# A change to a kernel

A Trainium2 kernel in Tile. Each change is traced through the code before it is run; then its result is given, and at the end why.

## The inputs

The reference program's inputs, by name, type and shape:

~~~text
L0_attn_x: float32 [4, 1024, 256]
L0_attn_Wqkvg: float32 [1024, 256]
L0_attn_bqkvg: float32 [1024]
L0_attn_wave_frequency: float32 [16]
L0_attn_wave_damping: float32 [16]
L0_attn_wave_phase: float32 [16]
L0_attn_field_coupling: float32 [16, 16]
L0_attn_Wout: float32 [256, 256]
L0_attn_bout: float32 [256]
L0_ffn_w_gate: float32 [704, 256]
L0_ffn_w_up: float32 [704, 256]
L0_ffn_w_down: float32 [256, 704]
L1_attn_w_qkv: float32 [256, 768]
L1_attn_w_out: float32 [256, 256]
L1_attn_b_out: float32 [256]
L1_ffn_Wr: float32 [256, 8]
L1_ffn_Wg: float32 [8, 256, 512]
L1_ffn_Wu: float32 [8, 256, 512]
L1_ffn_Wd: float32 [8, 512, 256]
L1_ffn_Sg: float32 [256, 512]
L1_ffn_Su: float32 [256, 512]
L1_ffn_Sd: float32 [512, 256]
~~~

## The kernel

This version passes the check below. Parts that the changes do not touch are left out, as marked.

~~~python
from contextlib import ExitStack
import concourse.bass as bass
import concourse.tile as tile
from concourse import mybir
from concourse.masks import make_identity
F32 = mybir.dt.float32
FR = mybir.dt.float32r
BF = mybir.dt.bfloat16
I32 = mybir.dt.int32
U32 = mybir.dt.uint32
AF = mybir.ActivationFunctionType
ALU = mybir.AluOpType
AX = mybir.AxisListType
PSUM = bass.MemoryType.PSUM
DRAM = bass.MemoryType.DRAM
P = 128
T = 4096
NB = 4
NS = 1024
D = 256
H = 16
HD = 16
G = 512
I = 704
NE = 8
ED = 512
TWO_PI = 6.283185307179586
PI = 3.141592653589793
def _split_2pi():
    import numpy as np
    c1 = np.float32(6.28125)
    c2 = np.float32(TWO_PI - 6.28125)
    c2 = np.frombuffer((np.frombuffer(c2.tobytes(), np.uint32) & np.uint32(0xFFFFF000)).tobytes(), np.float32)[0]
    c3 = np.float32(TWO_PI - float(c1) - float(c2))
    return float(c1), float(c2), float(c3)
class Net:
    def __init__(self, tc, ctx, a, out):
        self.tc, self.nc, self.a, self.out = tc, tc.nc, a, out
        self.ctx = ctx
        self.const = ctx.enter_context(tc.tile_pool(name="const", bufs=1))
        self.dram = ctx.enter_context(tc.tile_pool(name="dram", bufs=1, space=DRAM))
        self.ps = None
        self.n = 0
    def nm(self, s):
        self.n += 1
        return f"{s}_{self.n}"
    def mm(self, dt=F32):
        return self.ps.tile([P, 512], dt, tag="mm", name=self.nm("mm"))
    def mm3(self, out, wh, wl, xh, xl, first, last):
        nc = self.nc
        nc.tensor.matmul(out, wh, xh, start=first, stop=False)
        nc.tensor.matmul(out, wl, xh, start=False, stop=False)
        nc.tensor.matmul(out, wh, xl, start=False, stop=last)
    def split(self, hi, lo, src, he="act", le="dve"):
        nc = self.nc
        if he == "act":
            nc.scalar.activation(hi, src, AF.Copy)
        elif he == "dve":
            nc.vector.tensor_copy(hi, src)
        eng = nc.vector if le == "dve" else nc.gpsimd
        eng.tensor_tensor(lo, src, hi.bitcast(F32), ALU.subtract)
    def setup(self):
        nc = self.nc
        c = self.const
        self.ident = c.tile([P, P], F32, name="ident")
        make_identity(nc, self.ident)
        self.mhalf = c.tile([P, 8], F32, name="mhalf")
        nc.gpsimd.memset(self.mhalf, -0.5)
    def load_split(self, pool, ap, shape, name, le="dve", stage=None):
        nc = self.nc
        hi = pool.tile(shape, FR, name=name + "h")
        lo = pool.tile(shape, FR, name=name + "l")
        raw = stage.tile(shape, F32, tag="st_" + name, name=name + "r")
        nc.gpsimd.dma_start(out=hi, in_=ap)
        nc.sync.dma_start(out=raw, in_=ap)
        eng = nc.vector if le == "dve" else nc.gpsimd
        eng.tensor_tensor(lo, raw, hi.bitcast(F32), ALU.subtract)
        return hi, lo
    def layernorm(self, pool, xs, sums, n, dst=None):
        nc = self.nc
        t = lambda tag: pool.tile([P, n], F32, tag=tag, bufs=2, name=self.nm(tag))
        nm, ss, rs, nb = t("ln_nm"), t("ln_ss"), t("ln_rs"), t("ln_nb")
        nc.gpsimd.tensor_scalar(nm, sums, -1.0 / D, 1.0, ALU.mult, ALU.mult)
        for j in range(n):
            jk = pool.tile([P, D], BF, tag="ln_jk", bufs=2, name=self.nm("ln_jk"))
# ... lines 86 to 92 left out
    def resid(self, x, ps, sums, j, scale=1.0):
        self.nc.vector.scalar_tensor_tensor(x, ps, scale, x, ALU.mult, ALU.add, accum_out=sums[:, j : j + 1])
    def wave_tables(self, wp):
# ... lines 96 to 98 left out
        MAGIC = 1.5 * 2.0**23
        with self.tc.tile_pool(name="wt", bufs=1) as w:
            par = w.tile([P, 3], F32, name="par")
            nc.sync.dma_start(out=par, in_=a["wavepar"])
            ti = w.tile([P, 64], I32, name="ti")
            nc.gpsimd.iota(ti, pattern=[[1, 64]], base=0, channel_multiplier=64)
            nc.vector.tensor_scalar(ti, ti, 511, None, ALU.bitwise_and)
            tf = w.tile([P, 64], F32, name="tf")
            nc.vector.tensor_copy(tf, ti)
            om = par[:, 0:1]
            omh = w.tile([P, 1], F32, name="omh")
            oml = w.tile([P, 1], F32, name="oml")
            nc.vector.tensor_scalar(omh.bitcast(U32), om.bitcast(U32), 0xFFFFF000, None, ALU.bitwise_and)
            nc.vector.tensor_tensor(oml, om, omh, ALU.subtract)
            def t(name):
                return w.tile([P, 64], F32, name=name)
# ... lines 115 to 117 left out
            def rounded(dst, src):
                nc.vector.tensor_scalar(dst, src, 1.0 / TWO_PI, MAGIC, ALU.mult, ALU.add)
                nc.vector.tensor_scalar(dst, dst, MAGIC, None, ALU.subtract)
            def reduce2pi(dst, src):
                nc.vector.scalar_tensor_tensor(dst, n, -C1, src, ALU.mult, ALU.add)
                nc.vector.scalar_tensor_tensor(dst, n, -C2, dst, ALU.mult, ALU.add)
                nc.vector.scalar_tensor_tensor(dst, n, -C3, dst, ALU.mult, ALU.add)
# ... lines 125 to 129 left out
            for nm, src, shift in (("cw", r, PI / 2), ("sw", r, 0.0), ("cp", rb, PI / 2), ("sp", rb, 0.0)):
# ... lines 131 to 136 left out
                nc.scalar.activation(o, x, AF.Sin)
                outs.append(o)
            scr = self.dram.tile([4, 16, 512], F32, name="tabs")
            for i, o in enumerate(outs):
                nc.sync.dma_start(out=scr[i].rearrange("h (j u) -> (h j) u", u=64), in_=o)
            for i, nm in enumerate(("cw", "sw", "cp", "sp")):
                for cc in range(2):
                    tb = wp.tile([P, 512], F32, name=f"tab_{nm}{cc}")
                    for h in range(8):
                        nc.sync.dma_start(
                            out=tb[h * 16 : (h + 1) * 16, :],
                            in_=scr[i, cc * 8 + h : cc * 8 + h + 1, :].to_broadcast([16, 512]),
                        )
                    tabs[nm, cc] = tb
            ed = w.tile([P, 1], F32, name="ed")
            nc.scalar.activation(ed, par[:, 1:2], AF.Exp)
            nc.vector.tensor_scalar(ed, ed, 1.0, None, ALU.add)
            aq = w.tile([P, 1], F32, name="aq")
            nc.vector.reciprocal(aq, ed)
            lna = w.tile([P, 1], F32, name="lna")
# ... lines 157 to 161 left out
            sm = w.tile([P, 1], F32, name="sm")
            nc.vector.tensor_reduce(sm, ka, AX.X, ALU.add, apply_absolute_value=True)
            rsel = w.tile([P, 16], F32, name="rsel")
# ... lines 165 to 169 left out
            nrm = w.tile([16, 1], F32, name="nrm")
            nc.vector.tensor_scalar(nrm, pn[:16, :1], 1e-8, None, ALU.max)
            rn = w.tile([16, 1], F32, name="rn")
            nc.vector.reciprocal(rn, nrm)
            fc = w.tile([16, 16], F32, name="fc")
            nc.sync.dma_start(out=fc, in_=a["field_coupling"])
            mx = w.tile([16, 1], F32, name="mx")
            nc.vector.tensor_reduce(mx, fc, AX.X, ALU.max, negate=True)
            ef = w.tile([16, 16], F32, name="ef")
            es = w.tile([16, 1], F32, name="es")
            nc.scalar.activation(ef, fc, AF.Exp, bias=mx, accum_out=es)
            ei = w.tile([16, 1], F32, name="ei")
# ... lines 182 to 185 left out
            ct = w.tile([16, 16], F32, name="ct")
            nc.vector.tensor_scalar(ct, pt[:16, :16], rn, 0.5, ALU.mult, ALU.mult)
            esel = w.tile([16, 256], F32, name="esel")
# ... lines 189 to 191 left out
            dm = w.tile([P, 16], I32, name="dm")
            nc.gpsimd.iota(dm, pattern=[[-1, 16]], base=16, channel_multiplier=1)
            nc.vector.tensor_scalar(dm, dm, 15, None, ALU.bitwise_and)
            dmf = w.tile([P, 16], F32, name="dmf")
# ... lines 196 to 198 left out
            for kc in range(2):
                pm = self.mm()
                nc.tensor.matmul(pm[:, :16], esel[:, kc * P : (kc + 1) * P], ct, start=True, stop=True)
                m16 = w.tile([P, 16], F32, name=f"m16_{kc}")
                nc.vector.tensor_copy(m16, pm[:, :16])
                m = w.tile([P, 256], F32, name=f"m_{kc}")
# ... lines 205 to 210 left out
                mh = wp.tile([P, 256], FR, name=f"cmh{kc}")
                ml = wp.tile([P, 256], FR, name=f"cml{kc}")
                self.split(mh, ml, m, he="dve")
                self.cmh.append(mh)
                self.cml.append(ml)
            dpar = w.tile([P, 2], F32, name="dpar")
            nc.sync.dma_start(out=dpar, in_=a["damp2"])
            self.av = wp.tile([P, 2], F32, name="av")
            e2 = w.tile([P, 2], F32, name="e2")
# ... lines 220 to 223 left out
    def attn0_setup(self, wp):
        nc, a = self.nc, self.a
        with self.tc.tile_pool(name="a0st", bufs=1) as st:
            self.wqh, self.wql = self.load_split(wp, a["WqkvgT"].rearrange("(c p) m -> p c m", p=P), [P, 2, 1024], "wq", stage=st)
            self.woh, self.wol = self.load_split(wp, a["WoutT"].rearrange("(c p) m -> p c m", p=P), [P, 2, 256], "wo", stage=st)
            self.bq = wp.tile([P, 8], F32, name="bq")
            nc.sync.dma_start(out=self.bq, in_=a["bq2"])
            self.bgh = wp.tile([P, 2], F32, name="bgh")
            nc.vector.tensor_scalar(self.bgh, self.bq[:, 6:8], 0.5, None, ALU.mult)
            self.bo = wp.tile([P, 256], F32, name="bo")
            nc.sync.dma_start(out=self.bo, in_=a["bout"].to_broadcast([P, 256]))
            self.wave_tables(wp)
    def attn0(self, b, wk, X):
# ... lines 237 to 241 left out
        for blk in (1, 0):
            t0 = b * NS + blk * 512
            xh = wk.tile([P, 2, 512], FR, tag="xh", bufs=1, name=self.nm("xh"))
            xl = wk.tile([P, 2, 512], FR, tag="xl", bufs=1, name=self.nm("xl"))
            src = a["xT"][:, t0 : t0 + 512].rearrange("(c p) t -> p c t", p=P)
            nc.gpsimd.dma_start(out=xh, in_=src)
            for kc in range(2):
                xr = wk.tile([P, 512], F32, tag="t", bufs=9, name=self.nm("xr"))
                nc.sync.dma_start(out=xr, in_=src[:, kc, :])
                nc.gpsimd.tensor_tensor(xl[:, kc, :], xr, xh[:, kc, :].bitcast(F32), ALU.subtract)
            def proj(m):
# ... lines 253 to 264 left out
            def elu1(m, tag):
                ps = proj(m)
                e = wk.tile([P, 512], F32, tag="t", bufs=9, name=self.nm("e"))
                r = wk.tile([P, 512], F32, tag="t", bufs=9, name=self.nm("r"))
                nc.scalar.activation(e, ps, AF.Exp, bias=self.bq[:, m : m + 1])
                nc.scalar.activation(r, ps, AF.Relu, bias=self.bq[:, m : m + 1])
                f = wk.tile([P, 512], F32, tag="t", bufs=9, name=self.nm(tag))
                nc.vector.scalar_tensor_tensor(f, e, 1.0, r, ALU.min, ALU.add)
                return f
            for c in range(2):
                kf = elu1(2 + c, "kf")
                pv = proj(4 + c)
                dep = wk.tile([P, 512], F32, tag="t", bufs=9, name=self.nm("dep"))
                if blk == 1:
                    s = wk.tile([P, 1], F32, tag=f"sb{c}", name=self.nm("sb"))
                    nc.vector.scalar_tensor_tensor(dep, pv, self.bq[:, 4 + c : 5 + c], kf, ALU.add, ALU.mult, accum_out=s)
                    sb[c] = s
                else:
# ... lines 283 to 285 left out
                    for nm, e2 in (("cw", nc.vector), ("sw", nc.gpsimd)):
                        mt = wk.tile([P, 512], F32, tag="t", bufs=9, name=self.nm("mod"))
# ... lines 288 to 290 left out
                    for nm, om, e2 in (("cw", "cp", nc.vector), ("sw", "sp", nc.gpsimd)):
                        sc = wk.tile([P, 512], F32, tag="t", bufs=9, name=self.nm("scan"))
# ... lines 293 to 295 left out
                        dt = wk.tile([P, 512], F32, tag="t", bufs=9, name=self.nm("dem"))
                        e2.tensor_tensor(dt, sc, self.tabs[om, c], ALU.mult)
                        dem[nm] = dt
                    cv = wk.tile([P, 512], F32, tag="t", bufs=9, name=self.nm("cv"))
                    nc.vector.tensor_tensor(cv, dem["cw"], dem["sw"], ALU.add)
                    ch = wk.tile([P, 512], FR, tag=f"ch{c}", bufs=1, name=self.nm("ch"))
                    cl = wk.tile([P, 512], FR, tag=f"cl{c}", bufs=1, name=self.nm("cl"))
                    self.split(ch, cl, cv)
                    sb["h", c], sb["l", c] = ch, cl
            for c in range(2):
                qf = elu1(c, "qf")
                pg = proj(6 + c)
                tg = wk.tile([P, 512], F32, tag="t", bufs=9, name=self.nm("tg"))
                nc.scalar.activation(tg, pg, AF.Tanh, bias=self.bgh[:, c : c + 1], scale=0.5)
                q = wk.tile([P, 512], F32, tag="qg", bufs=5, name=self.nm("qg"))
                nc.vector.scalar_tensor_tensor(q, tg, 1.0, qf, ALU.add, ALU.mult)
                qg[blk, c] = q
        for mc in range(2):
# ... lines 314 to 324 left out
            fc = wk.tile([P, 1], F32, tag=f"fc{mc}", name=self.nm("fc"))
            nc.vector.tensor_copy(fc, pf[:, 510:511])
            o = wk.tile([P, 512], F32, tag="t", bufs=9, name=self.nm("o"))
            nc.vector.tensor_tensor(o[:, :511], pf[:, :511], qg[0, mc][:, :511], ALU.mult)
            nc.vector.tensor_tensor(o[:, 511:512], fc, qg[0, mc][:, 511:512], ALU.mult)
            o1 = wk.tile([P, 512], F32, tag="t", bufs=9, name=self.nm("o"))
            nc.vector.tensor_scalar(o1, qg[1, mc], fc, None, ALU.mult)
            for blk, ot in ((0, o), (1, o1)):
                hh = wk.tile([P, 512], FR, tag=f"oh{mc}", bufs=1, name=self.nm("oh"))
                ll = wk.tile([P, 512], FR, tag=f"ol{mc}", bufs=1, name=self.nm("ol"))
                self.split(hh, ll, ot)
                oh[blk, mc], ol[blk, mc] = hh, ll
        for half in range(2):
            t0 = b * NS + half * 512
            c0 = t0 // P
            nc.sync.dma_start(out=X[:, c0 : c0 + 4, :], in_=a["xN"][t0 : t0 + 512, :].rearrange("(j p) d -> p j d", p=P))
            res = []
            sums = wk.tile([P, 4], F32, tag="sums", bufs=2, name=self.nm("sums"))
            for j in range(4):
# ... lines 344 to 357 left out
                self.resid(x, po[:, :256], sums, j)
                res.append(x)
            self.layernorm(wk, res, sums, 4)
    def quant(self, pool, src, shape, tag, bufs=2, xn_eng="dve", out_eng="dve", m_eng="act"):
# ... lines 362 to 368 left out
        am = pool.tile([P, nb], F32, tag="am" + tag, bufs=bufs, name=self.nm("am"))
        nc.vector.tensor_reduce(am, v(src), AX.X, ALU.max, apply_absolute_value=True)
        ns = pool.tile([P, nb], F32, tag="ns" + tag, bufs=bufs, name=self.nm("ns"))
        nc.vector.tensor_scalar(ns, am, -1.0 / 6.0, -1e-12, ALU.mult, ALU.min)
        r = pool.tile([P, nb], F32, tag="rr" + tag, bufs=bufs, name=self.nm("rr"))
        nc.vector.reciprocal(r, ns)
        mxn = 704 if tag == "h" else n
        xn = pool.tile([P, mxn], F32, tag="xn" + tag, bufs=bufs, name=self.nm("xn"))
# ... lines 377 to 380 left out
        else:
            r2 = pool.tile([P, nb], F32, tag="r2" + tag, bufs=bufs, name=self.nm("r2"))
            nc.gpsimd.tensor_scalar(r2, r, shrink, 1.0, ALU.mult, ALU.mult)
            nc.gpsimd.tensor_tensor(v(xn), v(src), bc(r2), ALU.mult)
        m = pool.tile([P, mxn], F32, tag="qm" + tag, bufs=bufs, name=self.nm("qm"))
# ... lines 386 to 399 left out
    def ffn_setup(self, wp, st):
        nc, a = self.nc, self.a
        self.c0n = self.const.tile([P, 1], F32, name="c0n")
        nc.gpsimd.memset(self.c0n, -1.5 * 2.0**22)
        self.wgh = wp.tile([P, 2, 2, 704], FR, name="wgh")
        self.wgl = wp.tile([P, 2, 2, 704], FR, name="wgl")
        self.wdh = wp.tile([P, 6, 256], FR, name="wdh")
        self.wdl = wp.tile([P, 6, 256], FR, name="wdl")
        nc.vector.memset(self.wdh[0:64, 5, :].bitcast(F32), 0.0)
        nc.vector.memset(self.wdl[0:64, 5, :].bitcast(F32), 0.0)
        for gi, nm in enumerate(("wg", "wu")):
            for part in range(3):
                wt = st.tile([P, 704], F32, tag="h", bufs=2, name=self.nm("w"))
                w = wt[:, 0:512].rearrange("p (j k) -> p j k", k=256)
                if part < 2:
                    nc.sync.dma_start(out=w, in_=a[nm][part * 256 : (part + 1) * 256, :].rearrange("(j p) k -> p j k", p=P))
                else:
                    nc.sync.dma_start(out=w[:, 0, :], in_=a[nm][512:640, :])
                    nc.sync.dma_start(out=w[:, 1, :], in_=a[nm][576:704, :])
                w = self.quant(st, wt[:, 0:512], [512], "h").rearrange("p (j k) -> p j k", k=256)
                for kc in range(2):
# ... lines 421 to 429 left out
        for rt in range(2):
            w = st.tile([P, 704], F32, tag="h", bufs=2, name=self.nm("wd"))
            nc.sync.dma_start(out=w, in_=a["wd"][rt * P : (rt + 1) * P, :])
            w = self.quant(st, w, [704], "h")
            cs = slice(rt * P, (rt + 1) * P)
# ... lines 435 to 445 left out
    def ffn_units(self, blk, wk, X):
        nc = self.nc
        st = {}
        def f1(j):
            x = X[:, blk * 4 + j, :]
            xq = self.quant(wk, x, [256], "x", xn_eng="pool", out_eng="pool")
            pt = self.mm()
            for kc in range(2):
                nc.tensor.transpose(pt[:, kc * P : (kc + 1) * P], xq[:, kc * P : (kc + 1) * P], self.ident)
            xh = wk.tile([P, 256], FR, tag="fxh", name=self.nm("fxh"))
            xl = wk.tile([P, 256], FR, tag="fxl", name=self.nm("fxl"))
            self.split(xh, xl, pt[:, :256])
            st["x", j] = (xh, xl)
        def f2(j):
            xh, xl = st["x", j]
            h = wk.tile([P, 704], F32, tag="h", bufs=2, name=self.nm("h"))
            for hf in range(2):
                cs = slice(hf * 352, (hf + 1) * 352)
                gu = []
                for gi, tag in enumerate(("G", "U")):
                    pg = self.gu.tile([P, 512], F32, tag=tag, name=self.nm(tag))
                    o = pg[:, :352]
                    for kc in range(2):
# ... lines 469 to 472 left out
                        nc.tensor.matmul(o, xl[:, ks], wh, start=False, stop=kc == 1)
                    gu.append(o)
                nc.scalar.activation(h[:, cs], gu[0], AF.Silu)
                nc.vector.tensor_tensor(h[:, cs], h[:, cs], gu[1], ALU.mult)
            st["h", j] = h
        def f3(j):
            st["h", j] = self.quant(wk, st["h", j], [704], "h", xn_eng=self.hxn, m_eng=self.hm)
        def f4(j):
            h = st["h", j]
            hh = wk.tile([P, 6, P], FR, tag="hh", name=self.nm("hh"))
            hl = wk.tile([P, 6, P], FR, tag="hl", name=self.nm("hl"))
# ... lines 484 to 497 left out
            if j == 0:
                st["s"] = wk.tile([P, 4], F32, tag="sums", bufs=2, name=self.nm("sums"))
# ... lines 500 to 503 left out
    def fuse(self, wp, st, name, lT, r, mcs):
        nc = self.nc
        hi = wp.tile([P, 2, 256], FR, name=name + "h")
        lo = wp.tile([P, 2, 256], FR, name=name + "l")
        for mc in range(2):
            ps = self.mm()
            for kc in range(2):
                nc.tensor.matmul(ps[:, :256], lT(kc, mc), r(kc), start=kc == 0, stop=kc == 1)
            self.split(hi[:, mc, :], lo[:, mc, :], ps[:, :256])
        return hi, lo
    def attn1_setup(self, wp):
        nc, a = self.nc, self.a
        with self.tc.tile_pool(name="l1st", bufs=1) as st:
            wq = st.tile([P, 4, 256], F32, name="l1wq")
            nc.sync.dma_start(out=wq, in_=a["wqkvT"][0:512, :].rearrange("(c p) i -> p c i", p=P))
            wo = st.tile([P, 2, 256], F32, name="l1wo")
            nc.sync.dma_start(out=wo, in_=a["wout1"].rearrange("(c p) i -> p c i", p=P))
            ms = lambda mc: slice(mc * P, (mc + 1) * P)
            self.Ah, self.Al = self.fuse(wp, st, "A", lambda kc, mc: wq[:, kc, ms(mc)], lambda kc: wq[:, 2 + kc, :], 2)
            self.Bh, self.Bl = self.fuse(wp, st, "B", lambda kc, mc: wq[:, 2 + kc, ms(mc)], lambda kc: wo[:, kc, :], 2)
            self.bo1 = wp.tile([P, 256], F32, name="bo1")
            nc.sync.dma_start(out=self.bo1, in_=a["bout1"].to_broadcast([P, 256]))
            mf = st.tile([P, 256], F32, name="maskf")
            nc.gpsimd.memset(mf, 0.0)
            nc.gpsimd.affine_select(out=mf, in_=mf, pattern=[[-1, 256]], compare_op=ALU.is_ge, fill=-3.0e38, base=128, channel_multiplier=1)
            self.mask = wp.tile([P, 256], FR, name="mask")
            nc.vector.tensor_copy(self.mask, mf)
            self.identr = wp.tile([P, P], FR, name="identr")
            nc.vector.tensor_copy(self.identr, self.ident)
    def attn1_units(self, b, q, wk, X):
# ... lines 534 to 536 left out
        def prep():
            xh = wk.tile([P, 2, 640], FR, tag="x2h", bufs=2, name=self.nm("x2h"))
            xl = wk.tile([P, 2, 640], FR, tag="x2l", bufs=2, name=self.nm("x2l"))
# ... lines 540 to 551 left out
            yh = wk.tile([P, 2, 512], FR, tag="yh", bufs=1, name=self.nm("yh"))
            yl = wk.tile([P, 2, 512], FR, tag="yl", bufs=1, name=self.nm("yl"))
# ... lines 554 to 560 left out
        def sim(j):
# ... lines 562 to 571 left out
            zh = wk.tile([P, 256], FR, tag="zh", bufs=3, name=self.nm("zh"))
            zl = wk.tile([P, 256], FR, tag="zl", bufs=3, name=self.nm("zl"))
# ... lines 574 to 582 left out
            mx = wk.tile([P, 1], F32, tag="mx", bufs=3, name=self.nm("mx"))
            nc.vector.tensor_reduce(mx, s, AX.X, ALU.max)
            nm = wk.tile([P, 1], F32, tag="nmx", bufs=3, name=self.nm("nmx"))
            nc.vector.tensor_scalar(nm, mx, -1.0 / 16.0, None, ALU.mult)
            pe = wk.tile([P, 256], F32, tag="pe", name=self.nm("pe"))
            sm = wk.tile([P, 1], F32, tag="sm", bufs=3, name=self.nm("sm"))
            nc.scalar.activation(pe, s, AF.Exp, bias=nm, scale=1.0 / 16.0, accum_out=sm)
            ri = wk.tile([P, 1], F32, tag="ri", bufs=3, name=self.nm("ri"))
            nc.vector.reciprocal(ri, sm)
            st["p", w] = (pe, ri)
        def pv(j):
# ... lines 594 to 600 left out
            ph = wk.tile([P, 256], FR, tag="ph", name=self.nm("ph"))
            pl = wk.tile([P, 256], FR, tag="pl", name=self.nm("pl"))
# ... lines 603 to 613 left out
            if j == 0:
                st["s"] = wk.tile([P, 4], F32, tag="sums1", bufs=2, name=self.nm("sums1"))
            self.resid(x, o, st["s"], j, ri)
            if j == 3:
                self.layernorm(wk, [X[:, c0 + k, :] for k in range(4)], st["s"], 4)
                nc.sync.dma_start(
                    out=self.x3d[c0 * P : (c0 + 4) * P, :].rearrange("(j p) d -> p j d", p=P), in_=X[:, c0 : c0 + 4, :]
                )
# ... lines 622 to 627 left out
    def moe_scratch(self):
        self.EH = self.dram.tile([NE + 1, P, 3072], F32, name="EH")
        self.EL = self.dram.tile([NE + 1, P, 3072], F32, name="EL")
        self.x3d = self.dram.tile([T, D], F32, name="x3d")
        self.Y = self.dram.tile([2 * T + P, D], F32, name="Y")
    def moe_prep(self, st, e):
        nc, a = self.nc, self.a
        names = ("Wg", "Wu", "Wd") if e < NE else ("Sg", "Su", "Sd")
        for i, nm in enumerate(names):
            w = (a[nm][e] if e < NE else a[nm]).rearrange("(c p) n -> p c n", p=P)
            c = w.shape[1]
            for h in range(2):
                raw = st.tile([P, 512], F32, tag="eraw", name=self.nm("eraw"))
                hi = st.tile([P, 512], FR, tag="ehi", name=self.nm("ehi"))
                lo = st.tile([P, 512], FR, tag="elo", name=self.nm("elo"))
                src = w[:, h * c // 2 : (h + 1) * c // 2, :]
                vw = lambda t: t.rearrange("p (c n) -> p c n", c=c // 2)
                nc.sync.dma_start(out=vw(raw), in_=src)
                nc.gpsimd.dma_start(out=vw(hi), in_=src)
                nc.gpsimd.tensor_tensor(lo, raw, hi.bitcast(F32), ALU.subtract)
                cs = slice(i * 1024 + h * 512, i * 1024 + (h + 1) * 512)
                nc.sync.dma_start(out=self.EH[e, :, cs], in_=hi.bitcast(F32))
                nc.sync.dma_start(out=self.EL[e, :, cs], in_=lo.bitcast(F32))
    def shared_weights(self, wp):
        nc = self.nc
        self.sh = wp.tile([P, 3072], FR, name=self.nm("shw"))
        self.sl = wp.tile([P, 3072], FR, name=self.nm("slw"))
        nc.sync.dma_start(out=self.sh.bitcast(F32), in_=self.EH[NE])
        nc.sync.dma_start(out=self.sl.bitcast(F32), in_=self.EL[NE])
    def router_setup(self, wp, st):
        nc, a = self.nc, self.a
        wr = st.tile([P, 2, 8], F32, name="wr")
        nc.sync.dma_start(out=wr, in_=a["Wr"].rearrange("(c p) e -> p c e", p=P))
        self.wrh = wp.tile([P, 2, P], FR, name="wrh")
        self.wrl = wp.tile([P, 2, P], FR, name="wrl")
        nc.vector.memset(self.wrh.bitcast(F32), 0.0)
        nc.vector.memset(self.wrl.bitcast(F32), 0.0)
        self.split(self.wrh[:, :, 0:8], self.wrl[:, :, 0:8], wr)
    def xt_block(self, wk, x3, blk, tag, xb=1):
        nc = self.nc
        xh = wk.tile([P, 2, 512], FR, tag=tag + "h", bufs=xb, name=self.nm("x3h"))
        xl = wk.tile([P, 2, 512], FR, tag=tag + "l", bufs=xb, name=self.nm("x3l"))
        for kc in range(2):
            pt = self.mm()
            for j in range(4):
                nc.tensor.transpose(pt[:, j * P : (j + 1) * P], x3[:, blk * 4 + j, kc * P : (kc + 1) * P], self.ident)
            self.split(xh[:, kc, :], xl[:, kc, :], pt)
        return xh, xl
    def router(self, wk, xh, xl, L, blk):
# ... lines 677 to 681 left out
        for hf in range(2):
            lg = wk.tile([8, 256], F32, tag="lg", bufs=1, name=self.nm("lg"))
# ... lines 684 to 688 left out
    def expert_units(self, wk, w, xh, xl, S, emit, tag="r", hb=2):
        nc = self.nc
        st = {}
        def up(m):
            eh, el = w() if callable(w) else w
            if m == 0:
                st["hh"] = wk.tile([P, 4, S], FR, tag=tag + "hh", bufs=hb, name=self.nm("rhh"))
                st["hl"] = wk.tile([P, 4, S], FR, tag=tag + "hl", bufs=hb, name=self.nm("rhl"))
            pg, pu = self.mm(), self.mm()
            for ps, base in ((pg, 0), (pu, 1024)):
                for kc in range(2):
                    ws = slice(base + kc * 512 + m * P, base + kc * 512 + (m + 1) * P)
                    self.mm3(ps[:, :S], eh[:, ws], el[:, ws], xh[:, kc, :], xl[:, kc, :], kc == 0, kc == 1)
            sg = wk.tile([P, S], F32, tag=tag + "sg", name=self.nm("sg"))
            nc.scalar.activation(sg, pg[:, :S], AF.Silu)
            nc.vector.tensor_tensor(sg, sg, pu[:, :S], ALU.mult)
            self.split(st["hh"][:, m, :], st["hl"][:, m, :], sg)
        def down(s):
            eh, el = w() if callable(w) else w
            hh, hl = st["hh"], st["hl"]
            js = slice(s * P, (s + 1) * P)
            po = self.mm()
            o = po[:, :256]
            for k in range(4):
                ws = slice(2048 + k * 256, 2304 + k * 256)
                nc.tensor.matmul(o, hh[:, k, js], eh[:, ws], start=k == 0, stop=False)
                nc.tensor.matmul(o, hh[:, k, js], el[:, ws], start=False, stop=False)
                nc.tensor.matmul(o, hl[:, k, js], eh[:, ws], start=False, stop=k == 3)
            emit(s, o)
        return [lambda m=m: up(m) for m in range(4)], [lambda s=s: down(s) for s in range(S // P)]
    def shared_units(self, wk, X, blk, L=None, xb=1, tag="s"):
        nc = self.nc
        st = {}
        us = []
        def first():
            xh, xl = self.xt_block(wk, X, blk, "rx", xb)
            st["x"] = (xh, xl)
            if L is not None:
                self.router(wk, xh, xl, L, blk)
        us.append(first)
        for hf in range(2):
            def emit(s, o, hf=hf):
                x = X[:, blk * 4 + hf * 2 + s, :]
                nc.vector.tensor_tensor(x, o, x, ALU.add)
            def lazy(i, kind, hf=hf, emit=emit):
                if ("u", hf) not in st:
                    cs = slice(hf * 256, (hf + 1) * 256)
                    xh, xl = st["x"]
                    st["u", hf] = self.expert_units(wk, (self.sh, self.sl), xh[:, :, cs], xl[:, :, cs], 256, emit, tag=tag)
                st["u", hf][kind][i]()
            us += [lambda i=i, f=lazy: f(i, 0) for i in range(4)]
            us += [lambda i=i, f=lazy: f(i, 1) for i in range(2)]
        return us
    def routing(self, rp, L, S):
        nc, tc = self.nc, self.tc
        V = nc.vector
        ntl = (2 * T + NE * (S - 1)) // S
        sub = S // P
        nq = ntl * sub
        self.ntl, self.sub = ntl, sub
        n = [0]
        def t(shape, dt=F32):
            n[0] += 1
            return rp.tile(shape, dt, name=f"rt{n[0]}")
        b8 = lambda ap: ap[:, :, None].broadcast_to([P, 32, 8])
        w8i = t([P, 8], I32)
        nc.gpsimd.iota(w8i, pattern=[[-1, 8]], base=8, channel_multiplier=0)
        w8 = t([P, 8])
        V.tensor_copy(w8, w8i)
        w8b = w8[:, None, :].broadcast_to([P, 32, 8])
        tri = t([P, P])
        nc.gpsimd.memset(tri, 1.0)
        nc.gpsimd.affine_select(out=tri, in_=tri, pattern=[[1, P]], compare_op=ALU.is_gt, fill=0.0, base=0, channel_multiplier=-1)
        ones = t([P, P])
        nc.gpsimd.memset(ones, 1.0)
        rst = t([P, 8, 32])
        nc.gpsimd.memset(rst, 1.0)
        nc.gpsimd.memset(rst[:, :, 0:1], 0.0)
        ioi = t([P, P], I32)
        nc.gpsimd.iota(ioi, pattern=[[1, P]], base=0, channel_multiplier=0)
        iob = t([P, P], BF)
        V.tensor_copy(iob, ioi)
        pidi = t([P, 1], I32)
        nc.gpsimd.iota(pidi, pattern=[[1, 1]], base=0, channel_multiplier=1)
        pid = t([P, 1])
        V.tensor_copy(pid, pidi)
        cki = t([P, 2, 32], I32)
        nc.gpsimd.iota(cki, pattern=[[32, 2], [1, 32]], base=64, channel_multiplier=0)
        ck = t([P, 2, 32], BF)
        V.tensor_copy(ck, cki)
        tii = t([1, ntl], I32)
        nc.gpsimd.iota(tii, pattern=[[1, ntl]], base=0, channel_multiplier=0)
        tif = t([1, ntl])
        V.tensor_copy(tif, tii)
        mx = t([P, 32])
        sc = t([P, 32, 8])
        V.tensor_reduce(mx, L, AX.X, ALU.max)
        V.tensor_tensor(sc, L, b8(mx), ALU.subtract)
        nc.scalar.activation(sc, sc, AF.Exp)
        sm = t([P, 32])
        V.tensor_reduce(sm, sc, AX.X, ALU.add)
        V.reciprocal(sm, sm)
        V.tensor_tensor(sc, sc, b8(sm), ALU.mult)
        m, oh = [], []
        tmp = t([P, 32, 8])
        for k in range(2):
            mk, ix, o = t([P, 32]), t([P, 32]), t([P, 32, 8])
            V.tensor_reduce(mk, sc, AX.X, ALU.max)
            V.tensor_tensor(tmp, sc, b8(mk), ALU.is_ge)
            V.tensor_tensor(tmp, tmp, w8b, ALU.mult)
            V.tensor_reduce(ix, tmp, AX.X, ALU.max)
            V.tensor_tensor(o, w8b, b8(ix), ALU.is_equal)
            if k == 0:
                V.scalar_tensor_tensor(sc, o, -4.0, sc, ALU.mult, ALU.add)
            m.append(mk)
            oh.append(o)
        dn = t([P, 32])
        V.tensor_tensor(dn, m[0], m[1], ALU.add)
        V.tensor_scalar(dn, dn, 1e-20, None, ALU.add)
        V.reciprocal(dn, dn)
        self.wt = self.const.tile([P, 2, 32], F32, name="wt12")
        for k in range(2):
            V.tensor_tensor(self.wt[:, k, :], m[k], dn, ALU.mult)
        O = t([P, 8, 32])
        V.tensor_tensor(O.rearrange("p e c -> p c e"), oh[0], oh[1], ALU.add)
        inc = t([P, 8, 32])
        V.tensor_tensor_scan(
            inc.rearrange("p e c -> p (e c)"), rst.rearrange("p e c -> p (e c)"), O.rearrange("p e c -> p (e c)"), 0.0, ALU.mult, ALU.add
        )
        tp = t([P, 8])
        V.tensor_copy(tp, inc[:, :, 31])
        pp = self.mm()
        nc.tensor.matmul(pp[:, 0:8], tri, tp, start=True, stop=True)
        pp2 = self.mm()
        nc.tensor.matmul(pp2[:, 0:8], ones, tp, start=True, stop=True)
        MG = 1.5 * 2.0**23
        nt = t([P, 8])
        V.tensor_scalar(nt, pp2[:, 0:8], 1.0 / S, (S - 1.0) / S - 0.5 + 0.5 / S, ALU.mult, ALU.add)
        V.tensor_scalar(nt, nt, MG, MG, ALU.add, ALU.subtract)
        end = t([P, 8])
        V.tensor_tensor_scan(end, ones[:, 0:8], nt, 0.0, ALU.mult, ALU.add)
        base = t([P, 8])
        V.tensor_tensor(base, end, nt, ALU.subtract)
        V.tensor_scalar(base, base, float(S), None, ALU.mult)
        V.tensor_tensor(base, base, pp[:, 0:8], ALU.add)
        V.tensor_tensor(inc, inc, O, ALU.subtract)
        V.tensor_tensor(inc, inc, base[:, :, None].broadcast_to([P, 8, 32]), ALU.add)
        te = t([1, ntl, 8])
        V.tensor_tensor(
            te, tif[:, :, None].broadcast_to([1, ntl, 8]), end[0:1, None, :].broadcast_to([1, ntl, 8]), ALU.is_ge
        )
        ef = t([1, ntl])
        V.tensor_reduce(ef, te, AX.X, ALU.add)
        V.tensor_scalar(ef, ef, 7.0, None, ALU.min)
        self.eid = self.const.tile([1, ntl], I32, name="eid")
        V.tensor_copy(self.eid, ef)
        pm = self.mm()
        po = pm[:, : 2 * nq].rearrange("p (f q) -> p f q", f=2)
        for k in range(2):
            slot, hi_, jf = t([P, 32]), t([P, 32]), t([P, 32])
            V.tensor_tensor(tmp, oh[k], inc.rearrange("p e c -> p c e"), ALU.mult)
            V.tensor_reduce(slot, tmp, AX.X, ALU.add)
            V.tensor_scalar(hi_, slot, 1.0 / P, -0.5 + 0.5 / P, ALU.mult, ALU.add)
            V.tensor_scalar(hi_, hi_, MG, MG, ALU.add, ALU.subtract)
            V.scalar_tensor_tensor(jf, hi_, -float(P), slot, ALU.mult, ALU.add)
            hb, jb = t([P, 32], BF), t([P, 32], BF)
            V.tensor_copy(hb, hi_)
            V.tensor_copy(jb, jf)
            CH = 4
            for c0 in range(0, 32, CH):
                cs = slice(c0, c0 + CH)
                J = rp.tile([P, CH, P], BF, tag="J", bufs=2, name=self.nm("J"))
                R = rp.tile([P, CH, 2, nq], BF, tag="R", bufs=2, name=self.nm("R"))
                V.tensor_tensor(J, iob[:, None, :].broadcast_to([P, CH, P]), jb[:, cs, None].broadcast_to([P, CH, P]), ALU.is_equal)
                V.tensor_tensor(
                    R[:, :, 1, :], iob[:, None, 0:nq].broadcast_to([P, CH, nq]), hb[:, cs, None].broadcast_to([P, CH, nq]), ALU.is_equal
                )
                V.tensor_scalar(R[:, :, 0, :], R[:, :, 1, :], pid, None, ALU.mult)
                V.tensor_tensor(R[:, :, 1, :], R[:, :, 1, :], ck[:, k, cs, None].broadcast_to([P, CH, nq]), ALU.mult)
                for c in range(CH):
                    nc.tensor.matmul(
                        po, J[:, c, :], R[:, c, :, :], start=(k == 0 and c0 + c == 0), stop=(k == 1 and c0 + c == 31)
                    )
        fa, fb, oc, kb = t([P, nq]), t([P, nq]), t([P, nq]), t([P, nq])
        V.tensor_copy(fa, po[:, 0, :])
        V.tensor_copy(fb, po[:, 1, :])
        V.tensor_scalar(oc, fb, 63.5, None, ALU.is_ge)
        V.tensor_scalar(kb, fb, 95.5, None, ALU.is_ge)
        V.scalar_tensor_tensor(fb, oc, -64.0, fb, ALU.mult, ALU.add)
        V.scalar_tensor_tensor(fb, kb, -32.0, fb, ALU.mult, ALU.add)
        V.scalar_tensor_tensor(fa, fb, float(P), fa, ALU.mult, ALU.add)
        self.gix = self.const.tile([P, nq], I32, name="gix")
        V.tensor_copy(self.gix, fa)
        V.scalar_tensor_tensor(fa, kb, float(T), fa, ALU.mult, ALU.add)
        dmy = t([P, 1])
        V.tensor_scalar(dmy, pid, 2.0 * T, None, ALU.add)
        V.tensor_scalar(oc, oc, -1.0, 1.0, ALU.mult, ALU.add)
        V.scalar_tensor_tensor(fa, oc, dmy, fa, ALU.mult, ALU.add)
        self.six = self.const.tile([P, nq], I32, name="six")
        V.tensor_copy(self.six, fa)
    def routed_units(self, wk, ew, i, S):
        nc = self.nc
        sub = S // P
        st = {}
        def load():
            v = nc.sync.value_load(self.eid[0:1, i : i + 1], min_val=0, max_val=NE - 1)
            eh = ew.tile([P, 3072], FR, tag="eh", name=self.nm("eh"))
            el = ew.tile([P, 3072], FR, tag="el", name=self.nm("el"))
            nc.sync.dma_start(out=eh.bitcast(F32), in_=self.EH[bass.ds(v, 1)].rearrange("o p n -> (o p) n"))
            nc.sync.dma_start(out=el.bitcast(F32), in_=self.EL[bass.ds(v, 1)].rearrange("o p n -> (o p) n"))
            st["w"] = (eh, el)
            st["g"] = []
            for s in range(sub):
                g = wk.tile([P, 256], F32, tag="rg", bufs=2 * sub, name=self.nm("rg"))
                q = i * sub + s
                nc.gpsimd.indirect_dma_start(
                    out=g, out_offset=None, in_=self.x3d, in_offset=bass.IndirectOffsetOnAxis(ap=self.gix[:, q : q + 1], axis=0)
                )
                st["g"].append(g)
        def xt():
            xh = wk.tile([P, 2, S], FR, tag="rxh", name=self.nm("rxh"))
            xl = wk.tile([P, 2, S], FR, tag="rxl", name=self.nm("rxl"))
            for kc in range(2):
                pt = self.mm()
                for s in range(sub):
                    nc.tensor.transpose(pt[:, s * P : (s + 1) * P], st["g"][s][:, kc * P : (kc + 1) * P], self.ident)
                self.split(xh[:, kc, :], xl[:, kc, :], pt[:, :S])
            def emit(s, o):
                y = wk.tile([P, 256], F32, tag="ry", bufs=4, name=self.nm("ry"))
                nc.scalar.activation(y, o, AF.Copy)
                q = i * sub + s
                nc.gpsimd.indirect_dma_start(
                    out=self.Y, out_offset=bass.IndirectOffsetOnAxis(ap=self.six[:, q : q + 1], axis=0), in_=y, in_offset=None
                )
            st["up"], st["down"] = self.expert_units(wk, st["w"], xh, xl, S, emit)
        def ups():
            for u in st["up"]:
                u()
        def downs():
            for u in st["down"]:
                u()
        return load, xt, ups, downs
    def combine(self, wk, x3, blk):
        nc = self.nc
        ys = []
        for k in range(2):
            y = wk.tile([P, 4, 256], F32, tag=f"cy{k}", name=self.nm("cy"))
            r0 = k * T + blk * 512
            nc.sync.dma_start(out=y, in_=self.Y[r0 : r0 + 512, :].rearrange("(j p) d -> p j d", p=P))
            ys.append(y)
        res = []
        sums = wk.tile([P, 4], F32, tag="csums", bufs=2, name=self.nm("csums"))
        for j in range(4):
            c = blk * 4 + j
            x = x3[:, c, :]
            nc.vector.scalar_tensor_tensor(x, ys[0][:, j, :], self.wt[:, 0, c : c + 1], x, ALU.mult, ALU.add)
            self.resid(x, ys[1][:, j, :], sums, j, self.wt[:, 1, c : c + 1])
            res.append(x)
        self.layernorm(wk, res, sums, 4)
        nc.scalar.dma_start(
            out=self.out[blk * 512 : (blk + 1) * 512, :].rearrange("(j p) d -> p j d", p=P), in_=x3[:, blk * 4 : blk * 4 + 4, :]
        )
def net_kernel(tc, a, out, S=512, pre=1, post=2, hxn="pool", hm="act"):
    with ExitStack() as ctx:
        net = Net(tc, ctx, a, out)
        net.hxn, net.hm = hxn, hm
        net.setup()
        net.moe_scratch()
        net.a1 = {}
        pool = lambda st, name, bufs=1, **k: st.enter_context(tc.tile_pool(name=name, bufs=bufs, reuse_waits="tile", **k))
        X = net.const.tile([P, 32, 256], F32, name="X")
        L = net.const.tile([P, 32, 8], F32, name="L")
        with ExitStack() as ab:
            prep = pool(ab, "prep")
            fw = pool(ab, "fw")
            fk = pool(ab, "fk", 2)
            with ExitStack() as ph:
                net.ps = pool(ph, "psA", 8, space=PSUM)
                aw = pool(ph, "aw")
                net.attn0_setup(aw)
                ak = pool(ph, "ak", 2)
                net.attn0(0, ak, X)
                net.ffn_setup(fw, fk)
                for b in range(1, NB):
                    net.attn0(b, ak, X)
            net.moe_prep(prep, NE)
            with ExitStack() as ph:
                net.ps = pool(ph, "psB", 6, space=PSUM)
                net.gu = pool(ph, "gu", 1, space=PSUM)
                bw = pool(ph, "bw")
                net.attn1_setup(bw)
                net.router_setup(bw, bw)
                net.shared_weights(bw)
                bk = pool(ph, "bk", 2)
                ntile = 32
                lag = pre + post
                fu = [u for blk in range(8) for u in net.ffn_units(blk, fk, X)]
                au = [u for b in range(NB) for q in range(2) for u in net.attn1_units(b, q, bk, X)]
                su = []
                for blk in range(8):
                    us = net.shared_units(bk, X, blk, L)
                    if blk >= 8 - lag:
                        us = us[:1]
                    k = -(-len(us) // 4)
                    su += [us[i * k : (i + 1) * k] for i in range(4)]
                for t in range(ntile + 16):
                    for d, lagt in ((3, 3), (2, 2), (1, 1), (0, 0)):
                        i = t - lagt
                        if 0 <= i < ntile:
                            fu[i][d]()
                    i = t - 8
                    if 0 <= i < 32:
                        for u in au[i]:
                            u()
                    i = t - 13
                    if 0 <= i < 32:
                        for u in su[i]:
                            u()
                    if t % 4 == 0 and t // 4 < NE:
                        net.moe_prep(prep, t // 4)
        with ExitStack() as ph:
            net.ps = pool(ph, "psC", 8, space=PSUM)
            ew = pool(ph, "ew", 2)
            cs = pool(ph, "cs")
            ck = pool(ph, "ck", 2)
            net.shared_weights(cs)
            with tc.tile_pool(name="rp", bufs=1, reuse_waits="tile") as rp:
                net.routing(rp, L, S)
            n = net.ntl
            ru = [net.routed_units(ck, ew, i, S) for i in range(n)]
            ru[0][0]()
            for blk in range(8 - pre - post, 8 - post):
                for u in net.shared_units(ck, X, blk, None, 2, "r"):
                    u()
            ru[0][1]()
            for i in range(n):
                if i + 1 < n:
                    ru[i + 1][0]()
                ru[i][2]()
                if i + 1 < n:
                    ru[i + 1][1]()
                ru[i][3]()
            for blk in range(8 - post):
                net.combine(ck, X, blk)
            for blk in range(8 - post, 8):
                for u in net.shared_units(ck, X, blk, None, 2, "r"):
                    u()
                net.combine(ck, X, blk)
_IN_ORDER = [
    "xN", "xT", "WqkvgT", "WoutT", "bq2", "wavepar", "damp2", "field_coupling", "bout", "wg", "wu", "wd",
    "wqkvT", "wout1", "bout1", "Wr", "Wg", "Wu", "Wd", "Sg", "Su", "Sd",
]
def _layouts(d):
    import numpy as np
    f = lambda n: np.ascontiguousarray(np.asarray(d[n]))
    c = np.ascontiguousarray
    x = f("L0_attn_x").reshape(T, D)
    rep = np.repeat
    wf, wdp, wph = f("L0_attn_wave_frequency"), f("L0_attn_wave_damping"), f("L0_attn_wave_phase")
    return {
        "xN": x,
        "xT": c(x.T),
        "WqkvgT": c(f("L0_attn_Wqkvg").T),
        "WoutT": c(f("L0_attn_Wout").T),
        "bq2": c(f("L0_attn_bqkvg").reshape(8, P).T),
        "wavepar": c(np.stack([rep(wf, 8), rep(wdp, 8), rep(wph, 8)], 1)),
        "damp2": c(rep(wdp, 16).reshape(2, P).T),
        "field_coupling": f("L0_attn_field_coupling"),
        "bout": f("L0_attn_bout").reshape(1, D),
        "wg": f("L0_ffn_w_gate"),
        "wu": f("L0_ffn_w_up"),
        "wd": f("L0_ffn_w_down"),
        "wqkvT": c(f("L1_attn_w_qkv").T),
        "wout1": f("L1_attn_w_out"),
        "bout1": f("L1_attn_b_out").reshape(1, D),
        "Wr": f("L1_ffn_Wr"),
        "Wg": f("L1_ffn_Wg"),
        "Wu": f("L1_ffn_Wu"),
        "Wd": f("L1_ffn_Wd"),
        "Sg": f("L1_ffn_Sg"),
        "Su": f("L1_ffn_Su"),
        "Sd": f("L1_ffn_Sd"),
    }
def kernel(**inputs):
    import concourse.bacc as _bacc
    from concourse.bass_utils import run_bass_kernel_spmd as _run
    nc = _bacc.Bacc("TRN2", target_bir_lowering=False, num_devices=1, dynamic_dma_scratch_size=4096)
    lay = _layouts(inputs)
    arrays, a = {}, {}
    for name in _IN_ORDER:
        arr = lay[name]
        arrays[f"in_{name}_dram"] = arr
        a[name] = nc.dram_tensor(f"in_{name}_dram", arr.shape, mybir.dt.from_np(arr.dtype), kind="ExternalInput").ap()
    out = nc.dram_tensor("out_0_dram", (T, D), F32, kind="ExternalOutput").ap()
    with tile.TileContext(nc) as tc:
        net_kernel(tc, a, out)
    r = _run(nc, [arrays], core_ids=[0])
    return r.results[0]["out_0_dram"].reshape(NB, NS, D)
~~~

## The check

Each version is built for the chip and then run in the instruction-level simulator with its race detector on. The run must end, and the outputs must be finite and agree with the reference within bounds. A version can fail by a data race, a semaphore race, a deadlock, NaN or inf, wrong values, a read of memory that it has not written, or a refusal by the build. The simulator fills memory that was never written with NaN and refuses most reads of bytes that still belong to an earlier tile. Tile gives a tile its slot at its first write; tiles of one tag take their slots in the order in which the code first writes them, while other ready work may be reordered; a deadlock over slots is found when the kernel is built. The race detector takes semaphore waits and drains, with what follows from them, as order. Queue order serves between TensorE's matmuls and transposes, except in the row-tile case below; on another engine it does not order a compute instruction's write after an earlier compute instruction's read, whatever the distance. It also counts as data races, when nothing orders them, two engines on one PSUM bank and 32-partition quadrant, reads included; two matmuls from different row tiles of one tiling mode into one bank and quadrant; and two Pool instructions in which different Q7 cores both read or both write the same 16 partitions, the cores being counted from each operand's start partition. A wait on an engine's compute instruction covers its earlier compute instructions. Most reads of SBUF or PSUM bytes last written under another tensor's name are refused, padding included.

## Change 1, to the kernel above

~~~diff
--- before.py
+++ after.py
@@ -914,12 +914,15 @@
                     nc.tensor.transpose(pt[:, s * P : (s + 1) * P], st["g"][s][:, kc * P : (kc + 1) * P], self.ident)
                 self.split(xh[:, kc, :], xl[:, kc, :], pt[:, :S])
             def emit(s, o):
-                y = wk.tile([P, 256], F32, tag="ry", bufs=4, name=self.nm("ry"))
+                y = wk.tile([P, 256], F32, tag="ry", bufs=8, name=self.nm("ry"))
                 nc.scalar.activation(y, o, AF.Copy)
                 q = i * sub + s
-                nc.gpsimd.indirect_dma_start(
+                ins = nc.gpsimd.indirect_dma_start(
                     out=self.Y, out_offset=bass.IndirectOffsetOnAxis(ap=self.six[:, q : q + 1], axis=0), in_=y, in_offset=None
-                )
+                ).ins
+                self.tc.declare_no_dep(ins, group="scatter", reason="rows of one scatter are not in another")
+                self.tc.add_to_no_dep_group("scatter", ins)
+                self.scat.append(ins.name)
             st["up"], st["down"] = self.expert_units(wk, st["w"], xh, xl, S, emit)
         def ups():
             for u in st["up"]:
@@ -934,7 +937,11 @@
         for k in range(2):
             y = wk.tile([P, 4, 256], F32, tag=f"cy{k}", name=self.nm("cy"))
             r0 = k * T + blk * 512
-            nc.sync.dma_start(out=y, in_=self.Y[r0 : r0 + 512, :].rearrange("(j p) d -> p j d", p=P))
+            ins = nc.sync.dma_start(out=y, in_=self.Y[r0 : r0 + 512, :].rearrange("(j p) d -> p j d", p=P)).ins
+            for nm in self.scat:
+                self.tc.add_manual_dep(
+                    ins, nm, mybir.DependencyInfo(mybir.DependencyClass.Sync, mybir.DependencyReason.DATA), reason="reads every row"
+                )
             ys.append(y)
         res = []
         sums = wk.tile([P, 4], F32, tag="csums", bufs=2, name=self.nm("csums"))
@@ -955,6 +962,7 @@
         net.setup()
         net.moe_scratch()
         net.a1 = {}
+        net.scat = []
         pool = lambda st, name, bufs=1, **k: st.enter_context(tc.tile_pool(name=name, bufs=bufs, reuse_waits="tile", **k))
         X = net.const.tile([P, 32, 256], F32, name="X")
         L = net.const.tile([P, 32, 8], F32, name="L")
~~~

### Trace

1. The diff, hunk by hunk.
 - `emit`: tag `ry` goes from `bufs=4` to `bufs=8`, each slot [128, 256] F32, 1024 bytes per partition. The scatter into `self.Y` is declared free of dependences on group "scatter", is added to that group, and its name goes into `self.scat`.
 - `combine`: each `cy0`/`cy1` load of `self.Y` gets a Sync edge for every name in `self.scat`.
 - `net_kernel`: `net.scat = []` is created.

2. Does `self.scat` exist and hold every scatter before it is read? `net.scat = []` runs before any pool is opened. `emit` appends during `ru[i][3]()`, and both `combine` loops come after `for i in range(n)`. With S=512, `ntl = (8192 + 8*511)//512 = 12280//512 = 23`, sub = 4 and nq = 92, so the list holds 92 names at the first `combine`. The shared units use their own `emit` inside `shared_units`, which writes X and touches neither Y nor the list.

3. Space: `ry` grows by 4 * 1024 = 4096 bytes, so the last phase is added up.
 - const: X 32768, L 1024, ident 512, the small ones (mhalf, wt12, eid, gix, six, c0n) about 1120; near 35424.
 - ew: 2 tags * 2 slots * 12288 = 49152. cs: 24576.
 - ck: rg 8192, rxh and rxl 16384, rhh and rhl 32768, rsg 4096, ry 8192, cy0 and cy1 16384, layernorm and sums about 1200; near 87216.
 - rp while open: seven 1 KiB tiles 7168, J 2048, R 2944, the rest about 6800; near 18960.
 The total is near 215330 bytes. The partition has 224 KiB and the kernel sets `dynamic_dma_scratch_size=4096`, which leaves 225280. Nearly 10 KB remain, with part of layernorm unseen but made of small tags.

4. Slots of `ry`: scatter q reads `y` from slot q mod 8. For q = 0..7 the slots are fresh. At q = 8 the ScalarE copy must wait until scatter 0 has released slot 0; at q = 91 it waits for scatter 83. The release belongs to the tile `y`, not to Y, so the group declaration on Y rows does not obviously take it away, and no wait cycle forms through the slots: a scatter reads its own `y` and `six`, both written before it. What the declaration would do to the edge from the ScalarE write of `y` to the scatter: that writer is no member of group "scatter", so that edge stays.

5. The loads in `combine`: do they wait for all scatters? A load carries a Sync edge naming each of the 92 scatters. Each scatter is earlier in the program, so as a dependence of the load on the scatter no cycle arises, and a completed wait means landed data. The 8192 token rows are each written once, so reads are after writes.

6. What did the removed ordering protect? Formerly, every scatter into Y was ordered after the previous one, since both write `self.Y`. The new reason reads "rows of one scatter are not in another". Question: is that true of the indices? They come from
 `V.scalar_tensor_tensor(fa, kb, float(T), fa, ...)`,
 `V.tensor_scalar(dmy, pid, 2.0 * T, None, ALU.add)`,
 `V.tensor_scalar(oc, oc, -1.0, 1.0, ...)`,
 `V.scalar_tensor_tensor(fa, oc, dmy, fa, ALU.mult, ALU.add)`.
 For a slot holding a token, `oc` was 1 and becomes 0; the index is token + k*4096, unique. For an empty slot, fb and fa are 0, `oc` becomes 1 and the index is 8192 + p, where p is the partition. It does not depend on q. Y has `2 * T + P` = 8320 rows, so these are its 128 spare rows, and every block with an empty slot at partition p writes the same row 8192 + p.

7. Are there really two such blocks near each other? Slots total 23 * 512 = 11776, tokens 8192, so 3584 slots are empty. Ranks fill each expert's tiles from the front: `base` is the tile start times S, plus the rank across partitions. Blocks of 128 holding any token number at most 8192/128 + 8 = 72, so at least 92 - 72 = 20 blocks are wholly empty, for any routing. They lie only at the tails of the at most 8 last tiles of experts or in tiles past the last expert. A tail tile has at most 3 wholly empty blocks. Either some tile past the end is empty (4 blocks), or 20 blocks spread over 8 tail tiles, which gives some tile 3. So one tile always has at least two consecutive wholly empty blocks, for example s = 2 and s = 3. Both scatters then write exactly rows 8192..8319.

8. Does anything else order scatter q and q+1 of one tile? `downs` runs `down(0)` to `down(3)`, each emitting a ScalarE copy into a fresh slot and then a scatter. Scatter q+1 waits for its own copy into slot (q+1) mod 8; that copy waits for scatter q-7, not q. The matmuls wait on PSUM slots released by the copies, not by scatters. The gathers of `ru[i+1][0]()` write `rg`, whose slots are released by PE transposes. No wait on scatter q's completion stands between them.

9. Does the shared gpsimd queue serve? The Trainium skill, on DMA bandwidth and descriptors, states that two DMAs through the same engine and queue are not ordered in their writes; only the full completion semaphore orders them. So issue order gives nothing, and the two writes to row 8192 + p are unordered. The same page's demand for unique indices within one DMA holds here, since p differs per partition; the conflict is between DMAs.

10. Would values suffer? The spare rows are never loaded: `combine` reads r0 up to k*T + 4096, at most row 8191. So the outputs stay right and finite. The fault is two unordered writes to the same DRAM bytes, which the race detector counts whoever reads them. If the detector were to take a scatter's destination as all of Y, the overlap would be there too, on every pair.

11. Other places: `value_load`, the gathers from `x3d` and `shared_units` are untouched. `.ins` on the scatter's and load's results is a builder matter; the tile notes name `add_manual_dep(from_inst, to_inst.name, ...)`, the shape used here.

12. Weighing: the space sum closes, the loads' ordering closes, the slot ring closes. The claim behind the no-dependence group is false for the 8320-row tail: at least 20 empty blocks share rows 8192..8319, and consecutive ones in a tile have no wait between them, on any routing. The remaining doubt is how the detector sees an indirect destination under a declared group. The forecast is a data race on Y between two scatters.

Verdict before the run: it fails with a data race (chance of passing: 21 in 100).

### Result

The version failed with a data race.

~~~text
RaceCondition: Single-core race (core 0)
WRITE(Y_70) without proper synchronization with prior op WRITE(Y_70) that updates DMASW0_49 to 208, but this WRITE only waited on DMASW0_49 >= 192. Both are SDMA packets (numbered per (queue, engine) ring, over the whole run, in the order their producers registered them): prior is packet #96 on SWDGE queue 0 (qPoolDynamic) engine 1; current is packet #97 on SWDGE queue 0 (qPoolDynamic) engine 1: same ring (engine 1), but no packet from #96 up to (not including) #97 carries DMB or WB, and a bit on the later packet itself orders nothing before it. Remedy: DMB or WB on the earlier packet (or one  [cut]
Prior Instruction I-10558 :  PL DMACopy wait:S[Activation_49]>=920 out=[dt.float32@Y_70_set:[[256, 8320], [1, 256]]] in=[dt.float32@ry_2545_10554_set:[[256, 128], [1, 256]], dt.int32@six_9752_set+8:[[92, 128], [1, 1]], R[Pool_last_index_10556]] queue=qPoolDynamic mode=Copy oob_is_err=True cce_op=AluOpType.bypass single_packet=False ant_dge_precooked=False  update:S[DMASW0_49]+=16
Current Instruction I-10576 :  PL DMACopy wait:S[Activation_49]>=921 out=[dt.float32@Y_70_set:[[256, 8320], [1, 256]]] in=[dt.float32@ry_2547_10572_set:[[256, 128], [1, 256]], dt.int32@six_9752_set+9:[[92, 128], [1, 1]], R[Pool_last_index_10574]] queue=qPoolDynamic mode=Copy oob_is_err=True cce_op=AluOpType.bypass single_packet=False ant_dge_precooked=False  update:S[DMASW1_49]+=16
~~~

## Trying a fix

Steps 6 and 7 found this fault: prior I-10558 reads `six` column 8 and current I-10576 column 9, which are s=0 and s=1 of tile 2. Their empty slots share row 8192 + p of `Y_70`. Each empty slot needs its own row; the message is cut.

~~~diff
--- before.py
+++ after.py
@@ -626,9 +626,9 @@
             [lambda: sim(3), lambda: pv(2), lambda: pv(3)],
         ]
-    def moe_scratch(self):
+    def moe_scratch(self, S):
         self.EH = self.dram.tile([NE + 1, P, 3072], F32, name="EH")
         self.EL = self.dram.tile([NE + 1, P, 3072], F32, name="EL")
         self.x3d = self.dram.tile([T, D], F32, name="x3d")
-        self.Y = self.dram.tile([2 * T + P, D], F32, name="Y")
+        self.Y = self.dram.tile([2 * T + (2 * T + NE * (S - 1)) // S * S, D], F32, name="Y")
     def moe_prep(self, st, e):
         nc, a = self.nc, self.a
@@ -883,6 +883,10 @@
         dmy = t([P, 1])
         V.tensor_scalar(dmy, pid, 2.0 * T, None, ALU.add)
+        dq = t([P, nq])
+        V.tensor_scalar(dq, iob[:, 0:nq], float(P), None, ALU.mult)
+        V.tensor_scalar(dq, dq, dmy, None, ALU.add)
         V.tensor_scalar(oc, oc, -1.0, 1.0, ALU.mult, ALU.add)
-        V.scalar_tensor_tensor(fa, oc, dmy, fa, ALU.mult, ALU.add)
+        V.tensor_tensor(dq, oc, dq, ALU.mult)
+        V.tensor_tensor(fa, fa, dq, ALU.add)
         self.six = self.const.tile([P, nq], I32, name="six")
         V.tensor_copy(self.six, fa)
@@ -961,5 +965,5 @@
         net.hxn, net.hm = hxn, hm
         net.setup()
-        net.moe_scratch()
+        net.moe_scratch(S)
         net.a1 = {}
         net.scat = []
~~~

An empty slot now goes to row 8192 + 128*q + p, distinct for all 92 columns and 128 partitions; the last is 19967 of 19968 rows, exact in fp32. Token rows stay unique, so the group's reason holds. `dq` adds 384 bytes per partition to `rp`, against nearly 10 KB free. What remains doubtful is an order that the first race hid, such as the semaphores the scatters share or the loads' manual edges. Chance of passing: 83 in 100.

The patched version passed the check.

The run confirms that rows keyed by column and partition end the race with the scatters still in their group; it does not try other routings or values of S (not run on a chip). It cures the fault, and nothing of the change is given up: `bufs=8`, the group and the manual edges stay. `Y` grows by 11648 rows. The index and the size were not tested apart.

## Why change 1 failed

The rule comes from the message, and the Trainium skill, in "DMA: Bandwidth & Descriptors", agrees on the semaphore: two DMA writes on one queue are not ordered by the queue; a wait on the completion semaphore, or a barrier bit on an earlier packet of the same ring, orders them. Before the change, Tile's tracking of writes to `self.Y` made each scatter wait for the one before.

On a chip only the checker objects: real rows are unique, `combine` reads rows 0 to 8191 only, and the spare rows are never read (not run).

The trace in hindsight. Steps 6 to 9 decided it: shared spare rows, no wait between neighbouring scatters, no order from the queue.

Step 2 is false in "runs before any pool is opened": `Net.__init__` has already opened `const` and `dram`.

Step 5 rested on a guess about the manual edges. The patched version keeps them and its loads passed, though no run shows whether these edges alone order the loads. The message settles that a declared group does not silence the detector. The patched version answers the doubt in step 10: its scatters still share one declared group and pass, so overlap is judged by rows and not by the whole of `Y`.

To carry over. When scatters are declared independent because their rows are disjoint, work out the index of padding slots too: a spare row keyed by partition alone repeats across scatters, and queue order does not order the writes.
